# A change to a kernel

A Trainium2 kernel in Tile. Each change is traced through the code before it is run; then its result is given, and at the end why.

## The inputs

The reference program's inputs, by name, type and shape:

~~~text
x: float32 [32, 128, 512]
cond_1024: float32 [32, 512]
L0_cond_ln_g: float32 [512]
L0_cond_ln_b: float32 [512]
L0_cond_Wg: float32 [512, 512]
L0_cond_bg: float32 [512]
L0_cond_Wb: float32 [512, 512]
L0_cond_bb: float32 [512]
L0_cond_Wqkv: float32 [1536, 512]
L0_cond_bqkv: float32 [1536]
L0_cond_Wp: float32 [512, 512]
L0_cond_bp: float32 [512]
L0_cond_W1: float32 [2048, 512]
L0_cond_b1: float32 [2048]
L0_cond_W2: float32 [512, 2048]
L0_cond_b2: float32 [512]
L1_cond_norm1_w: float32 [512]
L1_cond_film1_w: float32 [512, 1024]
L1_cond_film1_b: float32 [1024]
L1_cond_q_w: float32 [512, 512]
L1_cond_q_b: float32 [512]
L1_cond_k_w: float32 [512, 512]
L1_cond_k_b: float32 [512]
L1_cond_v_w: float32 [512, 512]
L1_cond_v_b: float32 [512]
L1_cond_proj_w: float32 [512, 512]
L1_cond_proj_b: float32 [512]
L1_cond_norm2_w: float32 [512]
L1_cond_film2_w: float32 [512, 1024]
L1_cond_film2_b: float32 [1024]
L1_cond_mlp_w1: float32 [512, 2048]
L1_cond_mlp_b1: float32 [2048]
L1_cond_mlp_w2: float32 [2048, 512]
L1_cond_mlp_b2: float32 [512]
~~~

## The kernel

This version passes the check below. Lines that stand in the diff are not repeated here, as marked.

~~~python
from contextlib import ExitStack
import concourse.bass as bass
import concourse.tile as tile
from concourse import mybir
from concourse.bass import ts
# ... lines 6 to 11 stand in the diff
B, N, D = 32, 128, 512
P = 128
KC = D // P
HEADS, HD = 16, 32
F = 4 * D
FC = F // P
G = 4
NG = B // G
# ... lines 20 to 445 stand in the diff
    nc = bacc.Bacc("TRN2", target_bir_lowering=False, num_devices=1)
    arrays, args = {}, []
    for name, v in feeds.items():
        v = np.ascontiguousarray(v)
        arrays[f"in_{name}"] = v
        args.append(
            nc.dram_tensor(
                f"in_{name}", v.shape, mybir.dt.from_np(v.dtype), kind="ExternalInput"
            ).ap()
        )
    args.append(nc.dram_tensor("out_dram", (B * N, D), FP, kind="ExternalOutput").ap())
    with tile.TileContext(nc) as tc:
        cond_seq_kernel(tc, *args)
    r = run_bass_kernel_spmd(nc, [arrays], core_ids=[0])
    return r.results[0]["out_dram"].reshape(B, N, D)
~~~

## The check

Each version is built for the chip and then run in the instruction-level simulator with its race detector on. The run must end, and the outputs must be finite and agree with the reference within bounds. A version can fail by a data race, a semaphore race, a deadlock, NaN or inf, wrong values, a read of memory that it has not written, or a refusal by the build. The simulator fills memory that was never written with NaN and refuses most reads of bytes that still belong to an earlier tile. Tile gives a tile its slot at its first write; tiles of one tag take their slots in the order in which the code first writes them, while other ready work may be reordered; a deadlock over slots is found when the kernel is built.

## Change 1, to the kernel above

~~~diff
--- before.py
+++ after.py
@@ -6,6 +6,9 @@
 from concourse.masks import make_identity
 from concourse._compat import with_exitstack
 FP = mybir.dt.float32
+FR = mybir.dt.float32r
+HP = mybir.dt.float16
+BF = mybir.dt.bfloat16
 AF = mybir.ActivationFunctionType
 ALU = mybir.AluOpType
 AX = mybir.AxisListType
@@ -20,426 +23,484 @@
 EPS_LN = 1e-5
 EPS_RMS = 1e-6
 ISD = float(D) ** -0.5
-(C_BQ0, C_BK0, C_BG, C_BB, C_LNG, C_LNB, C_SC1, C_SH1, C_N1, C_BQ1, C_BK1,
- C_SC2, C_SH2, C_N2, C_B1) = range(0, 60, 4)
+C_BQ0, C_BK0, C_BV0, C_BQ1, C_BK1, C_BV1, C_B1 = range(0, 28, 4)
 NCOLS = C_B1 + FC
-R_BV0, R_BP0, R_BV1, R_BP1, R_B2 = range(5)
+(R_BG, R_LNG, R_LNB, R_BB, R_SC1, R_SH1, R_N1, R_SC2, R_SH2, R_N2,
+ R_BP0, R_BP1, R_B2) = range(13)
+PARTS = ((0, 0), (0, 1), (1, 0))
 @with_exitstack
 def cond_seq_kernel(ctx: ExitStack, tc, x, condT, wcond, w0, w1, wm1, wm2, cols, rows, out):
     nc = tc.nc
     ctx.enter_context(nc.allow_non_contiguous_dma(reason="broadcast rows"))
     const = ctx.enter_context(tc.tile_pool(name="const", bufs=1))
-    xp = ctx.enter_context(tc.tile_pool(name="xp", bufs=1))
-    wp = ctx.enter_context(tc.tile_pool(name="wp", bufs=8))
-    big = ctx.enter_context(tc.tile_pool(name="big", bufs=1))
-    mid = ctx.enter_context(tc.tile_pool(name="mid", bufs=5))
+    big = ctx.enter_context(tc.tile_pool(name="big", bufs=16))
+    hp = ctx.enter_context(tc.tile_pool(name="hp", bufs=2))
+    xp = ctx.enter_context(tc.tile_pool(name="xp", bufs=3))
+    pp = ctx.enter_context(tc.tile_pool(name="pp", bufs=14))
     sm = ctx.enter_context(tc.tile_pool(name="sm", bufs=4))
     dram = ctx.enter_context(tc.tile_pool(name="dram", bufs=1, space=bass.MemoryType.DRAM))
-    ps_mm = ctx.enter_context(tc.tile_pool(name="ps_mm", bufs=4, space=bass.MemoryType.PSUM))
-    ps_acc = ctx.enter_context(tc.tile_pool(name="ps_acc", bufs=4, space=bass.MemoryType.PSUM))
+    ps_mm = ctx.enter_context(tc.tile_pool(name="ps_mm", bufs=2, space=bass.MemoryType.PSUM))
+    ps_s = ctx.enter_context(tc.tile_pool(name="ps_s", bufs=2, space=bass.MemoryType.PSUM))
+    ps_e = ctx.enter_context(tc.tile_pool(name="ps_e", bufs=4, space=bass.MemoryType.PSUM))
     def mm_tile(name):
         return ps_mm.tile([P, D], FP, tag="mm", name=name)
-    def acc_tile(name):
-        return ps_acc.tile([P, D], FP, tag="acc", name=name)
-    def e_tile(name):
-        return mid.tile([P, D], FP, tag="e", name=name, bufs=6)
-    def m_tile(name):
-        return mid.tile([P, D], FP, tag="m", name=name, bufs=5)
-    def row_tile(r):
-        t = mid.tile([P, D], FP, tag="row", name=f"row{r}", bufs=3)
-        nc.sync.dma_start(out=t, in_=rows[r].partition_broadcast(P))
-        return t
+    def s_tile(name):
+        return ps_s.tile([P, D], FP, tag="s", name=name)
+    def e_bank(name):
+        return ps_e.tile([P, D], FP, tag="e", name=name)
+    def w_tile(name, dt=FR, shape=(P, KC, D)):
+        return big.tile(list(shape), dt, tag="w", name=name)
+    def p_tile(name, dt=FP, shape=(P, D)):
+        return pp.tile(list(shape), dt, tag="p", name=name)
+    def h_tile(name):
+        return xp.tile([P, D], FP, tag="h", name=name, bufs=3)
     def chunks(t, n=KC):
         return t.rearrange("p (c f) -> p c f", c=n)
+    def load(t, src):
+        nc.sync.dma_start(out=t, in_=src)
+        return t
+    def row_of(r, n=P, make=p_tile):
+        t = make(f"row{r}")
+        load(t[:n], rows[r].partition_broadcast(n))
+        return t
     ident = const.tile([P, P], FP, name="ident")
     make_identity(nc, ident)
-    neghalf = const.tile([P, G], FP, name="neghalf")
+    neghalf = const.tile([P, 1], FP, name="neghalf")
     nc.gpsimd.memset(neghalf, -0.5)
-    cT = const.tile([P, KC, B], FP, name="cT")
-    nc.sync.dma_start(out=cT, in_=condT)
-    col = const.tile([P, NCOLS], FP, name="col")
-    nc.sync.dma_start(out=col, in_=cols)
-    def colv(o, n=KC):
-        return col[:, o : o + n]
-    def colb(o):
-        return col[:, o : o + KC, None].to_broadcast([P, KC, B])
+    cT = load(const.tile([P, KC, B], FP, name="cT"), condT)
+    col = load(const.tile([P, NCOLS], FP, name="col"), cols)
+    def colb(name, o):
+        t = p_tile(name, shape=(P, KC, P))
+        nc.vector.tensor_copy(t, col[:, o : o + KC, None].to_broadcast([P, KC, P]))
+        return t
+    def split_sb(pair, sl, src):
+        hi, lo = (t[sl] for t in pair)
+        nc.vector.tensor_copy(hi, src)
+        nc.gpsimd.tensor_tensor(lo, src, hi.bitcast(FP), ALU.subtract)
+    def split_ps(pair, sl, ps):
+        hi, lo = (t[sl] for t in pair)
+        nc.scalar.copy(hi, ps)
+        nc.vector.tensor_tensor(lo, ps, hi.bitcast(FP), ALU.subtract)
+    def w_pair(name):
+        return w_tile(f"{name}h"), w_tile(f"{name}l")
+    def load_split(name, src):
+        pair = w_pair(name)
+        for k in range(KC):
+            st = load(p_tile(f"{name}s{k}"), src[:, k])
+            split_sb(pair, (slice(None), k), st)
+        return pair
+    def mm3(ps, terms):
+        n = len(terms) * len(PARTS)
+        j = 0
+        for a, b in terms:
+            for pa, pb in PARTS:
+                nc.tensor.matmul(ps, a[pa], b[pb], start=(j == 0), stop=(j == n - 1))
+                j += 1
+    def sub(pair, *sl):
+        return tuple(t[(slice(None), *sl)] for t in pair)
+    mod = [dram.tile([B, D], FP, name=f"mod{j}") for j in range(6)]
     def cond_product(j):
+        wc = load(w_tile(f"wc{j}", FP), wcond[:, j])
         ps = mm_tile(f"psc{j}")
-        psv = ps[:, : KC * B].rearrange("p (c b) -> p c b", c=KC)
-        for oc in range(KC):
-            w = e_tile(f"wc{j}_{oc}")
-            nc.sync.dma_start(out=w, in_=wcond[j, oc])
-            wv = chunks(w)
+        for k in range(KC):
+            nc.tensor.matmul(ps[:B], cT[:, k, :], wc[:, k, :], start=(k == 0), stop=(k == KC - 1))
+        return ps[:B]
+    def cond_l0():
+        g = p_tile("cg")[:B]
+        a = p_tile("ca")[:B]
+        b = p_tile("cb")[:B]
+        ps = cond_product(0)
+        nc.vector.tensor_tensor(g, ps, row_of(R_BG, B)[:B], ALU.add)
+        nc.vector.tensor_tensor(a, g, row_of(R_LNG, B)[:B], ALU.mult)
+        nc.sync.dma_start(out=mod[0], in_=a)
+        nc.vector.tensor_tensor(g, g, row_of(R_LNB, B)[:B], ALU.mult)
+        nc.vector.tensor_tensor(g, g, row_of(R_BB, B)[:B], ALU.add)
+        ps = cond_product(1)
+        nc.vector.tensor_tensor(b, ps, g, ALU.add)
+        nc.sync.dma_start(out=mod[1], in_=b)
+    def cond_l1(i, r_sc, r_sh, r_n):
+        a = p_tile(f"ca{i}")[:B]
+        b = p_tile(f"cb{i}")[:B]
+        ps = cond_product(2 + 2 * i)
+        nc.vector.scalar_tensor_tensor(a, ps, 1.0, row_of(r_sc, B)[:B], ALU.add, ALU.add)
+        nc.vector.tensor_tensor(a, a, row_of(r_n, B)[:B], ALU.mult)
+        nc.sync.dma_start(out=mod[2 + 2 * i], in_=a)
+        ps = cond_product(3 + 2 * i)
+        nc.vector.tensor_tensor(b, ps, row_of(r_sh, B)[:B], ALU.add)
+        nc.sync.dma_start(out=mod[3 + 2 * i], in_=b)
+    def mod_tile(j, b):
+        t = xp.tile([P, D], FP, tag="ab", name=f"mod{j}_{b}", bufs=4)
+        return load(t, mod[j][b].partition_broadcast(P))
+    xs = [[x[ts(b, P), :] for b in range(B)]]
+    for n in range(2):
+        xs.append([dram.tile([P, D], FP, name=f"xs{n}_{b}") for b in range(B)])
+    def load_x(layer, b, tag="x"):
+        t = xp.tile([P, D], FP, tag=tag, name=f"{tag}{layer}_{b}", bufs=3)
+        return load(t, xs[layer][b])
+    def stats_of(name, t, kind):
+        st = sm.tile([P, 6], FP, tag="st", name=f"st{name}")
+        nc.vector.bn_stats(st, t)
+        mv = sm.tile([P, 2], FP, tag="mv", name=f"mv{name}")
+        nc.vector.bn_aggr(mv, st)
+        v = sm.tile([P, 1], FP, tag="v", name=f"v{name}")
+        if kind == "ln":
+            nc.vector.tensor_scalar(v, mv[:, 1:2], EPS_LN, None, ALU.add)
+        else:
+            nc.vector.scalar_tensor_tensor(
+                v, mv[:, 0:1], mv[:, 0:1], mv[:, 1:2], ALU.mult, ALU.add
+            )
+            nc.vector.tensor_scalar(v, v, EPS_RMS, None, ALU.add)
+        r = sm.tile([P, 1], FP, tag="r", name=f"r{name}")
+        nc.gpsimd.tensor_tensor(r, v, neghalf, ALU.pow)
+        return mv[:, 0:1], r
+    wu = const.tile([P, D], FP, tag="row", bufs=3, name="wu")
+    def prep(layer, g):
+        name = f"n{layer}_{g}"
+        pair = tuple(hp.tile([P, KC, D], FR, tag="hT", name=f"{name}{q}") for q in "hl")
+        full = w_tile(f"{name}f", FP) if layer == 1 else None
+        us = sm.tile([P, G], FP, tag="us", name=f"us{name}") if layer == 1 else None
+        for i in range(G):
+            b = g * G + i
+            X = load_x(layer, b)
+            m, r = stats_of(f"{name}_{i}", X, "rms" if layer else "ln")
+            sc, sh = mod_tile(2 * layer, b), mod_tile(2 * layer + 1, b)
+            h = h_tile(f"h{name}_{i}")
+            if layer == 0:
+                nc.vector.scalar_tensor_tensor(h, X, m, sc, ALU.subtract, ALU.mult)
+                nc.vector.scalar_tensor_tensor(h, h, r, sh, ALU.mult, ALU.add)
+            else:
+                nc.vector.scalar_tensor_tensor(h, X, r, sc, ALU.mult, ALU.mult)
+                nc.vector.tensor_tensor(h, h, sh, ALU.add)
+            ps = s_tile(f"pst{name}_{i}")
+            for c in range(KC):
+                nc.tensor.transpose(ps[:, ts(c, P)], h[:, ts(c, P)], ident)
+            if layer == 1:
+                junk = h_tile(f"hu{name}_{i}")
+                nc.vector.scalar_tensor_tensor(
+                    junk, h, 1.0, wu, ALU.mult, ALU.mult, accum_out=us[:, i : i + 1]
+                )
+                nc.scalar.copy(full[:, :, ts(i, P)], chunks(ps))
+            split_ps(pair, (slice(None), slice(None), ts(i, P)), chunks(ps))
+        return pair, full, us
+    row0 = const.tile([P, D], FP, tag="row", bufs=3, name="row0")
+    row1 = const.tile([P, D], FP, tag="row", bufs=3, name="row1")
+    def l0_row(wp):
+        bvb = colb("bvb0", C_BV0)
+        ps = mm_tile("psrow0")
+        for k in range(KC):
+            nc.tensor.matmul(ps, bvb[:, k], wp[:, k], start=(k == 0), stop=(k == KC - 1))
+        bp = row_of(R_BP0)
+        nc.vector.scalar_tensor_tensor(row0, ps, ISD, bp, ALU.mult, ALU.add)
+    def values0(g, hT, w):
+        vs = []
+        for i in range(G):
+            if i % 2 == 0:
+                pair = w_tile(f"v{g}_{i}", BF, (P, 2, HEADS, 3, HD))
+            v = pair[:, i % 2]
+            ps = mm_tile(f"psv{g}_{i}")
+            mm3(ps, [(sub(hT, k, ts(i, P)), sub(w, k)) for k in range(KC)])
+            psv = ps.rearrange("p (h d) -> p h d", h=HEADS)
+            nc.scalar.copy(v[:, :, 0], psv)
+            r = h_tile(f"vr{g}_{i}")
+            rv = r.rearrange("p (h d) -> p h d", h=HEADS)
+            nc.vector.tensor_tensor(rv, psv, v[:, :, 0], ALU.subtract)
+            nc.scalar.copy(v[:, :, 1], rv)
+            nc.gpsimd.tensor_tensor(v[:, :, 2], rv, v[:, :, 1], ALU.subtract)
+            vs.append(v)
+        return vs
+    def qk0(g, c, hT, wq, wk):
+        name = f"{g}_{c}"
+        res = []
+        for w, bias, nm in ((wq, C_BQ0, "q"), (wk, C_BK0, "k")):
+            ps = mm_tile(f"ps{nm}{name}")
+            mm3(ps, [(sub(w, k, ts(c, P)), sub(hT, k)) for k in range(KC)])
+            t = p_tile(f"{nm}{name}")
+            nc.scalar.activation(
+                t, ps, AF.Identity, bias=col[:, bias + c : bias + c + 1], scale=1.0
+            )
+            res.append(t)
+        return res
+    def energies(g, c, q, k):
+        name = f"{g}_{c}"
+        banks = [e_bank(f"pse{name}_{r}") for r in range(4)]
+        for i in range(G):
+            for r in range(4):
+                nc.tensor.matmul(
+                    banks[r][:, ts(i, P)],
+                    q[32 * r : 32 * r + 32, ts(i, P)],
+                    k[32 * r : 32 * r + 32, ts(i, P)],
+                    start=True, stop=True,
+                )
+        total = sm.tile([P, 4, G], FP, tag="total", name=f"total{name}")
+        eTs = []
+        for r in range(4):
+            nm = sm.tile([P, G], FP, tag="nm", name=f"nm{name}_{r}", bufs=8)
+            nc.vector.tensor_reduce(nm, chunks(banks[r]), AX.X, ALU.max, negate=True)
+            e = p_tile(f"e{name}_{r}")
+            for i in range(G):
+                nc.scalar.activation(
+                    e[:, ts(i, P)], banks[r][:, ts(i, P)], AF.Exp,
+                    bias=nm[:, i : i + 1], scale=1.0, accum_out=total[:, r, i : i + 1],
+                )
+            e2 = p_tile(f"e2{name}_{r}", HP, (P, 2, D))
+            nc.vector.tensor_copy(e2[:, 0], e)
+            nc.gpsimd.tensor_tensor(e2[:, 1], e, e2[:, 0], ALU.subtract)
+            eT = p_tile(f"eT{name}_{r}", HP, (P, 2 * G, P))
+            nc.sync.dma_start_transpose(out=eT, in_=e2.rearrange("p a f -> p (a f)"))
+            eTs.append(eT)
+        inv = sm.tile([P, 4, G], FP, tag="inv", name=f"inv{name}")
+        nc.vector.reciprocal(inv, total)
+        nc.vector.tensor_scalar(inv, inv, ISD, None, ALU.mult)
+        return eTs, inv
+    def heads_out(g, c, eTs, inv, vs, o):
+        for i in range(G):
+            name = f"{g}_{c}_{i}"
+            ps = s_tile(f"pso{name}")
+            for r in range(4):
+                v = vs[i][:, 4 * c + r].rearrange("p a d -> p (a d)")
+                for a in range(2):
+                    nc.tensor.matmul(
+                        ps[:, ts(r, 3 * HD)], eTs[r][:, a * G + i], v,
+                        start=(a == 0), stop=(a == 1),
+                    )
+            psv = ps[:, : 4 * 3 * HD].rearrange("p (r a d) -> p r a d", r=4, a=3)
+            t = sm.tile([P, 4, HD], FP, tag="ot", name=f"ot{name}", bufs=2)
+            nc.scalar.copy(t, psv[:, :, 1])
+            nc.vector.tensor_tensor(t, psv[:, :, 2], t, ALU.add)
+            nc.vector.tensor_tensor(t, psv[:, :, 0], t, ALU.add)
+            nc.gpsimd.tensor_tensor(
+                o[:, i, ts(c, P)].rearrange("p (r d) -> p r d", r=4), t,
+                inv[:, :, i : i + 1].to_broadcast([P, 4, HD]), ALU.mult,
+            )
+    def l0_end(g, i, o, w):
+        b = g * G + i
+        ps = s_tile(f"psot{b}")
+        for c in range(KC):
+            nc.tensor.transpose(ps[:, ts(c, P)], o[:, i, ts(c, P)], ident)
+        oT = tuple(p_tile(f"oT{b}{q}", FR) for q in "hl")
+        split_ps(oT, (slice(None),), ps)
+        ps = mm_tile(f"psp{b}")
+        mm3(ps, [(sub(oT, ts(k, P)), sub(w, k)) for k in range(KC)])
+        X = load_x(0, b, "xe")
+        nc.gpsimd.tensor_tensor(X, X, row0, ALU.add)
+        nc.vector.tensor_tensor(X, ps, X, ALU.add)
+        m, r = stats_of(f"e{b}", X, "ln")
+        sc, sh = mod_tile(0, b), mod_tile(1, b)
+        t = h_tile(f"te{b}")
+        nc.vector.scalar_tensor_tensor(t, X, m, sc, ALU.subtract, ALU.mult)
+        nc.gpsimd.tensor_tensor(X, X, sh, ALU.add)
+        nc.vector.scalar_tensor_tensor(X, t, r, X, ALU.mult, ALU.add)
+        nc.sync.dma_start(out=xs[1][b], in_=X)
+    def layer0(g, h, w, between):
+        hT = h[0]
+        wq, wk, wv, wp = w
+        o = w_tile(f"o{g}", FP)
+        q, k = qk0(g, 0, hT, wq, wk)
+        vs = values0(g, hT, wv)
+        es = []
+        for c in range(KC):
+            es.append(energies(g, c, q, k))
+            if c + 1 < KC:
+                q, k = qk0(g, c + 1, hT, wq, wk)
+            else:
+                nxt = between()
+            if c:
+                heads_out(g, c - 1, *es[c - 1], vs, o)
+        heads_out(g, KC - 1, *es[KC - 1], vs, o)
+        for i in range(G):
+            l0_end(g, i, o, wp)
+        return nxt
+    cq = const.tile([P, KC], FP, name="cq")
+    def l1_weights():
+        wqT, wkT, wvT, wp = (load(w_tile(f"w1r{j}", FP), w1[:, j]) for j in range(4))
+        pairs = []
+        for nm, a, bb in (("m", wqT, wkT), ("vp", wvT, wp)):
+            pair = w_pair(f"w1{nm}")
+            for c in range(KC):
+                ps = mm_tile(f"ps{nm}{c}")
+                for k in range(KC):
+                    nc.tensor.matmul(
+                        ps, a[:, k, ts(c, P)], bb[:, k], start=(k == 0), stop=(k == KC - 1)
+                    )
+                split_ps(pair, (slice(None), c), ps)
+            pairs.append(pair)
+        ps = mm_tile("pscq")
+        for c in range(KC):
             for k in range(KC):
                 nc.tensor.matmul(
-                    psv[:, oc, :], wv[:, k, :], cT[:, k, :],
+                    ps[:, c : c + 1], wkT[:, k, ts(c, P)], col[:, C_BQ1 + k : C_BQ1 + k + 1],
                     start=(k == 0), stop=(k == KC - 1),
                 )
-        return psv
-    A0 = const.tile([P, KC, B], FP, name="A0")
-    B0 = const.tile([P, KC, B], FP, name="B0")
-    def cond_l0():
-        gam = m_tile("gam")[:, : KC * B].rearrange("p (c b) -> p c b", c=KC)
-        tmpc = m_tile("tmpc")[:, : KC * B].rearrange("p (c b) -> p c b", c=KC)
-        psg = cond_product(0)
-        nc.vector.tensor_tensor(gam, psg, colb(C_BG), ALU.add)
-        nc.vector.tensor_tensor(A0, gam, colb(C_LNG), ALU.mult)
-        nc.vector.tensor_tensor(tmpc, gam, colb(C_LNB), ALU.mult)
-        psb = cond_product(1)
-        nc.vector.tensor_tensor(B0, psb, colb(C_BB), ALU.add)
-        nc.vector.tensor_tensor(B0, B0, tmpc, ALU.add)
-    ab_dram = dram.tile([2, B, D], FP, name="ab_dram")
-    def cond_l0_rows():
-        for i, src in ((0, A0), (1, B0)):
-            ps = mm_tile(f"psr{i}")
+        nc.vector.tensor_copy(cq, ps[:, :KC])
+        for nm, o, w in (("wu", C_BK1, wqT), ("row1", C_BV1, wp)):
+            bb = colb(f"b{nm}", o)
+            ps = mm_tile(f"ps{nm}")
+            for k in range(KC):
+                nc.tensor.matmul(ps, bb[:, k], w[:, k], start=(k == 0), stop=(k == KC - 1))
+            if nm == "wu":
+                nc.vector.tensor_copy(wu, ps)
+            else:
+                nc.vector.tensor_tensor(row1, ps, row_of(R_BP1), ALU.add)
+        return pairs
+    def layer1(g, h, w, between):
+        hT, full, us = h
+        wm, wvp = w
+        T = []
+        for c in range(KC):
+            ps = mm_tile(f"psT{g}_{c}")
+            mm3(ps, [(sub(wm, k, ts(c, P)), sub(hT, k)) for k in range(KC)])
+            t = p_tile(f"T{g}_{c}")
+            nc.scalar.activation(t, ps, AF.Identity, bias=cq[:, c : c + 1], scale=1.0)
+            T.append(t)
+        vs = []
+        for i in range(G):
+            ps = mm_tile(f"psV{g}_{i}")
+            mm3(ps, [(sub(hT, k, ts(i, P)), sub(wvp, k)) for k in range(KC)])
+            v = tuple(p_tile(f"V{g}_{i}{q}", FR) for q in "hl")
+            split_ps(v, (slice(None),), ps)
+            vs.append(v)
+        ps = e_bank(f"pss{g}")
+        for i in range(G):
             for c in range(KC):
-                nc.tensor.transpose(ps[:B, ts(c, P)], src[:, c, :], ident)
-            r = m_tile(f"abrow{i}")
-            nc.vector.tensor_copy(r[:B], ps[:B])
-            nc.sync.dma_start(out=ab_dram[i], in_=r[:B])
-    S = [const.tile([P, KC, B], FP, name=f"S{i}") for i in range(2)]
-    H = [const.tile([P, KC, B], FP, name=f"H{i}") for i in range(2)]
-    def cond_l1(i, c_sc, c_sh, c_n):
-        pss = cond_product(2 + 2 * i)
-        nc.vector.tensor_tensor(S[i], pss, colb(c_sc), ALU.add)
-        nc.vector.tensor_scalar(S[i], S[i], 1.0, None, ALU.add)
-        nc.vector.tensor_tensor(S[i], S[i], colb(c_n), ALU.mult)
-        psh = cond_product(3 + 2 * i)
-        nc.vector.tensor_tensor(H[i], psh, colb(c_sh), ALU.add)
-    X = [xp.tile([P, D], FP, name=f"X{b}", tag=f"X{b}") for b in range(B)]
-    def load_x(g):
-        for b in range(g * G, g * G + G):
-            nc.sync.dma_start(out=X[b], in_=x[ts(b, P), :])
-    def load_w(src, name, q):
-        t = wp.tile([P, KC, D], FP, tag="w", name=f"{name}{q}")
-        nc.sync.dma_start(out=t, in_=src[:, q])
-        return t
-    def rstd_of(v, n, name):
-        r = sm.tile([P, G], FP, tag="rstd", name=name)
-        nc.gpsimd.tensor_tensor(r[:, :n], v[:, :n], neghalf[:, :n], ALU.pow)
-        return r
-    def stats_of(b, mv):
-        st = sm.tile([P, 6], FP, tag="st", name=f"st{b}")
-        nc.vector.bn_stats(st, X[b])
-        nc.vector.bn_aggr(mv, st)
-    def prep(kind, g, row):
-        name = f"{kind}{g}"
-        mv = sm.tile([P, G, 2], FP, tag="mv", name=f"mv{name}")
-        for i in range(G):
-            stats_of(g * G + i, mv[:, i, :])
-        v = sm.tile([P, G], FP, tag="v", name=f"v{name}")
-        if kind == "a":
-            nc.vector.tensor_scalar(v, mv[:, :, 1], EPS_LN, None, ALU.add)
-        else:
-            nc.vector.tensor_tensor(v, mv[:, :, 0], mv[:, :, 0], ALU.mult)
-            nc.vector.tensor_tensor(v, v, mv[:, :, 1], ALU.add)
-            nc.vector.tensor_scalar(v, v, EPS_RMS, None, ALU.add)
-        r = rstd_of(v, G, f"r{name}")
-        sc, sh = {"a": (A0, B0), "b": (S[0], H[0]), "c": (S[1], H[1])}[kind]
-        hT = big.tile([P, KC, D], FP, tag="hT", name=f"hT{name}", bufs=2)
-        for i in range(G):
-            b = g * G + i
-            xn = m_tile(f"xn{name}_{i}")
-            if kind == "a":
-                nc.vector.tensor_scalar(
-                    xn, X[b], mv[:, i, 0:1], r[:, i : i + 1], ALU.subtract, ALU.mult
+                nc.tensor.matmul(
+                    ps[:, ts(i, P)], T[c][:, ts(i, P)], full[:, c, ts(i, P)],
+                    start=(c == 0), stop=(c == KC - 1),
                 )
-            else:
-                nc.vector.tensor_scalar(xn, X[b], r[:, i : i + 1], None, ALU.mult)
-            nc.gpsimd.tensor_tensor(X[b], X[b], row, ALU.add)
-            ps = mm_tile(f"pst{name}_{i}")
-            for c in range(KC):
-                nc.tensor.transpose(ps[:, ts(c, P)], xn[:, ts(c, P)], ident)
-            for c in range(KC):
-                if c % 2:
-                    nc.scalar.activation(
-                        hT[:, c, ts(i, P)], ps[:, ts(c, P)], AF.Identity,
-                        bias=sh[:, c, b : b + 1], scale=sc[:, c, b : b + 1],
-                    )
-                else:
-                    nc.vector.tensor_scalar(
-                        hT[:, c, ts(i, P)], ps[:, ts(c, P)],
-                        sc[:, c, b : b + 1], sh[:, c, b : b + 1], ALU.mult, ALU.add,
-                    )
-        return hT
-    def proj_T(dst, w, hT, bias, name):
-        for oc in range(KC):
-            ps = mm_tile(f"{name}_{oc}")
-            for k in range(KC):
-                nc.tensor.matmul(
-                    ps, w[:, k, ts(oc, P)], hT[:, k, :], start=(k == 0), stop=(k == KC - 1)
-                )
-            if oc % 2:
-                nc.vector.tensor_scalar(dst[:, oc, :], ps, bias[:, oc : oc + 1], None, ALU.add)
-            else:
-                nc.scalar.activation(
-                    dst[:, oc, :], ps, AF.Identity, bias=bias[:, oc : oc + 1], scale=1.0
-                )
-    def qk(w, hT, c_q, c_k, name):
-        qT = big.tile([P, KC, D], FP, tag="qT", name=f"qT{name}")
-        kT = big.tile([P, KC, D], FP, tag="kT", name=f"kT{name}")
-        proj_T(qT, w[0], hT, colv(c_q), f"psq{name}")
-        proj_T(kT, w[1], hT, colv(c_k), f"psk{name}")
-        return qT, kT
-    def values(w, hT, row, name):
-        vs = []
-        for i in range(G):
-            ps = mm_tile(f"psv{name}_{i}")
-            for k in range(KC):
-                nc.tensor.matmul(
-                    ps, hT[:, k, ts(i, P)], w[2][:, k, :], start=(k == 0), stop=(k == KC - 1)
-                )
-            v = mid.tile([P, D], FP, tag="val", name=f"val{name}_{i}", bufs=4)
-            nc.vector.tensor_tensor(v, ps, row, ALU.add)
-            vs.append(v)
-        return vs
-    def out_proj(w, oT, b, name):
-        ps = mm_tile(f"psp{name}")
-        for k in range(KC):
-            nc.tensor.matmul(
-                ps, oT[:, ts(k, P)], w[3][:, k, :], start=(k == 0), stop=(k == KC - 1)
-            )
-        nc.vector.tensor_tensor(X[b], ps, X[b], ALU.add)
-    def energies(qT, kT, i, name):
-        banks = [acc_tile(f"pse{name}_{r}") for r in range(4)]
-        for c in range(KC):
-            for r in range(4):
-                nc.tensor.matmul(
-                    banks[r][:, ts(c, P)],
-                    qT[32 * r : 32 * r + 32, c, ts(i, P)],
-                    kT[32 * r : 32 * r + 32, c, ts(i, P)],
-                    start=True, stop=True,
-                )
-        total = sm.tile([P, HEADS], FP, tag="total", name=f"total{name}")
-        es = []
-        for r in range(4):
-            nm = sm.tile([P, KC], FP, tag="nm", name=f"nm{name}_{r}", bufs=8)
-            nc.vector.tensor_reduce(nm, chunks(banks[r]), AX.X, ALU.max, negate=True)
-            e = e_tile(f"e{name}_{r}")
-            for c in range(KC):
-                h = 4 * c + r
-                nc.scalar.activation(
-                    e[:, ts(c, P)], banks[r][:, ts(c, P)], AF.Exp,
-                    bias=nm[:, c : c + 1], scale=1.0, accum_out=total[:, h : h + 1],
-                )
-            es.append(e)
-        return es, total
-    def transposed(e, name, make, on_act=False):
-        ps = mm_tile(f"ps{name}")
-        for c in range(KC):
-            nc.tensor.transpose(ps[:, ts(c, P)], e[:, ts(c, P)], ident)
-        t = make(name)
-        if on_act:
-            nc.scalar.copy(t, ps)
-        else:
-            nc.vector.tensor_copy(t, ps)
-        return t
-    def heads_out(es, total, vs, i, name):
-        inv = sm.tile([P, HEADS], FP, tag="inv", name=f"inv{name}")
-        nc.vector.reciprocal(inv, total)
-        nc.vector.tensor_scalar(inv, inv, ISD, None, ALU.mult)
-        ps = mm_tile(f"pso{name}")
-        for r in range(4):
-            aT = es[r]
-            for c in range(KC):
-                h = 4 * c + r
-                nc.tensor.matmul(
-                    ps[:, ts(h, HD)], aT[:, ts(c, P)], vs[i][:, ts(h, HD)],
-                    start=True, stop=True,
-                )
-        o = m_tile(f"o{name}")
-        nc.vector.tensor_tensor(
-            o.rearrange("p (h d) -> p h d", h=HEADS),
-            ps.rearrange("p (h d) -> p h d", h=HEADS),
-            inv[:, :, None].to_broadcast([P, HEADS, HD]),
-            ALU.mult,
-        )
-        return o
-    def l0_end(b):
-        at = mid.tile([P, D], FP, tag="ab", name=f"At{b}", bufs=3)
-        nc.sync.dma_start(out=at, in_=ab_dram[0, b].partition_broadcast(P))
-        bt = mid.tile([P, D], FP, tag="ab", name=f"Bt{b}", bufs=3)
-        nc.sync.dma_start(out=bt, in_=ab_dram[1, b].partition_broadcast(P))
-        mv = sm.tile([P, 2], FP, tag="mv2", name=f"mve{b}")
-        stats_of(b, mv)
-        v = sm.tile([P, G], FP, tag="v", name=f"ve{b}")
-        nc.vector.tensor_scalar(v[:, :1], mv[:, 1:2], EPS_LN, None, ALU.add)
-        r = rstd_of(v, 1, f"re{b}")
-        t = m_tile(f"te{b}")
-        nc.vector.scalar_tensor_tensor(t, X[b], mv[:, 0:1], at, ALU.subtract, ALU.mult)
-        nc.gpsimd.tensor_tensor(X[b], X[b], bt, ALU.add)
-        nc.vector.scalar_tensor_tensor(X[b], t, r[:, 0:1], X[b], ALU.mult, ALU.add)
-    def step_a(g, hT, w, row_v, between):
-        name = f"a{g}"
-        qT, kT = qk(w, hT, C_BQ0, C_BK0, name)
-        cur = energies(qT, kT, 0, f"{name}_0")
-        vs = values(w, hT, row_v, name)
         nxt = between()
-        for i in range(G):
-            b = g * G + i
-            es, total = cur
-            es = [transposed(e, f"aT{b}_{r}", e_tile) for r, e in enumerate(es)]
-            if i + 1 < G:
-                cur = energies(qT, kT, i + 1, f"{name}_{i + 1}")
-            o = heads_out(es, total, vs, i, f"{name}_{i}")
-            oT = transposed(o, f"oTa{b}", m_tile)
-            out_proj(w, oT, b, f"{name}_{i}")
-            l0_end(b)
-        return nxt
-    def step_b(g, hT, w, row_v, between):
-        name = f"b{g}"
-        qT, kT = qk(w, hT, C_BQ1, C_BK1, name)
-        ps = acc_tile(f"pss{name}")
-        for i in range(G):
-            for k in range(KC):
-                nc.tensor.matmul(
-                    ps[:, ts(i, P)], qT[:, k, ts(i, P)], kT[:, k, ts(i, P)],
-                    start=(k == 0), stop=(k == KC - 1),
-                )
-        vs = values(w, hT, row_v, name)
-        nm = sm.tile([P, G], FP, tag="nm", name=f"nm{name}", bufs=8)
-        nc.vector.tensor_reduce(nm, chunks(ps), AX.X, ALU.max, negate=True)
+        nm = sm.tile([P, G], FP, tag="nm", name=f"nm1_{g}", bufs=8)
+        nc.vector.tensor_reduce(nm, chunks(ps), AX.X, ALU.max)
+        nc.vector.tensor_tensor(nm, nm, us, ALU.add)
+        nc.vector.tensor_tensor(nm, us, nm, ALU.subtract)
         nc.vector.tensor_scalar(nm, nm, ISD, None, ALU.mult)
-        total = sm.tile([P, G], FP, tag="total", name=f"total{name}")
-        e = e_tile(f"e{name}")
+        total = sm.tile([P, G], FP, tag="total", name=f"total1_{g}")
+        e = p_tile(f"e1_{g}")
         for i in range(G):
             nc.scalar.activation(
                 e[:, ts(i, P)], ps[:, ts(i, P)], AF.Exp,
                 bias=nm[:, i : i + 1], scale=ISD, accum_out=total[:, i : i + 1],
             )
-        inv = sm.tile([P, G], FP, tag="inv", name=f"inv{name}")
+        inv = sm.tile([P, G], FP, tag="inv", name=f"inv1_{g}")
         nc.vector.reciprocal(inv, total)
-        for i in range(G):
-            nc.vector.tensor_scalar(
-                e[:, ts(i, P)], e[:, ts(i, P)], inv[:, i : i + 1], None, ALU.mult
-            )
-        nxt = between()
-        aT = transposed(e, f"aT{name}", e_tile)
+        nc.vector.tensor_tensor(
+            chunks(e), chunks(e), inv[:, :, None].to_broadcast([P, G, P]), ALU.mult
+        )
+        pst = s_tile(f"psaT{g}")
+        for i in range(G):
+            nc.tensor.transpose(pst[:, ts(i, P)], e[:, ts(i, P)], ident)
+        aT = tuple(p_tile(f"aT{g}{q}", FR) for q in "hl")
+        split_ps(aT, (slice(None),), pst)
         for i in range(G):
             b = g * G + i
-            pso = acc_tile(f"pso{name}_{i}")
-            for c in range(KC):
-                nc.tensor.matmul(
-                    pso[:, ts(c, P)], vs[i][:, ts(c, P)], aT[:, ts(i, P)],
-                    start=True, stop=True,
-                )
-            oT = m_tile(f"oTb{b}")
-            nc.scalar.copy(oT, pso)
-            out_proj(w, oT, b, f"{name}_{i}")
+            ps = e_bank(f"pso1_{b}")
+            mm3(ps, [(sub(aT, ts(i, P)), vs[i])])
+            X = load_x(1, b, "xe")
+            nc.gpsimd.tensor_tensor(X, X, row1, ALU.add)
+            nc.vector.tensor_tensor(X, ps, X, ALU.add)
+            nc.sync.dma_start(out=xs[2][b], in_=X)
         return nxt
-    def step_c(g, hT, wa, wb, between):
-        name = f"c{g}"
+    def layer2(g, h, wa, wb, row2, between):
+        hT = h[0]
         def hidden(f):
-            ps = mm_tile(f"psh{name}_{f}")
-            for k in range(KC):
-                nc.tensor.matmul(
-                    ps, wa[f // 4][:, k, ts(f % 4, P)], hT[:, k, :],
-                    start=(k == 0), stop=(k == KC - 1),
-                )
-            u = e_tile(f"u{name}_{f}")
+            ps = mm_tile(f"psh{g}_{f}")
+            mm3(ps, [(sub(wa[f // 4], k, ts(f % 4, P)), sub(hT, k)) for k in range(KC)])
+            u = h_tile(f"u{g}_{f}")
             nc.scalar.activation(u, ps, AF.Gelu, bias=col[:, C_B1 + f : C_B1 + f + 1], scale=1.0)
-            return u
+            pair = tuple(p_tile(f"u{g}_{f}{q}", FR) for q in "hl")
+            split_sb(pair, (slice(None),), u)
+            return pair
+        us = [hidden(0), hidden(1)]
+        accs = [e_bank(f"acc{g}_{i}") for i in range(G)]
         nxt = None
-        us = [hidden(0), hidden(1)]
-        accs = [acc_tile(f"acc{name}_{i}") for i in range(G)]
         for f in range(FC):
             if f + 2 < FC:
                 us.append(hidden(f + 2))
-            if f == FC // 2:
+            elif f + 2 == FC:
                 nxt = between()
             for i in range(G):
-                nc.tensor.matmul(
-                    accs[i], us[f][:, ts(i, P)], wb[f // 4][:, f % 4, :],
-                    start=(f == 0), stop=(f == FC - 1),
-                )
+                for j, (pa, pb) in enumerate(PARTS):
+                    nc.tensor.matmul(
+                        accs[i], us[f][pa][:, ts(i, P)], wb[f // 4][pb][:, f % 4, :],
+                        start=(f == 0 and j == 0), stop=(f == FC - 1 and j == len(PARTS) - 1),
+                    )
         for i in range(G):
             b = g * G + i
-            nc.vector.tensor_tensor(X[b], accs[i], X[b], ALU.add)
-            nc.sync.dma_start(out=out[ts(b, P), :], in_=X[b])
+            X = load_x(2, b, "xe")
+            nc.gpsimd.tensor_tensor(X, X, row2, ALU.add)
+            nc.vector.tensor_tensor(X, accs[i], X, ALU.add)
+            nc.sync.dma_start(out=out[ts(b, P), :], in_=X)
         return nxt
     cond_l0()
-    load_x(0)
-    wA = [load_w(w0, "wA", q) for q in range(4)]
-    row_a = row_tile(R_BV0), row_tile(R_BP0)
-    cond_l0_rows()
-    hT = prep("a", 0, row_a[1])
-    load_x(1)
-    wB = [load_w(w1, "wB", q) for q in range(4)]
-    for g in range(2, NG):
-        load_x(g)
-    nxt_rows = {}
+    h = prep(0, 0)
+    wA = [load_split(f"w0{n}", w0[:, j]) for j, n in enumerate("qkv")]
+    wp0 = load(w_tile("w0praw", FP), w0[:, 3])
+    pair = w_pair("w0p")
+    for k in range(KC):
+        split_sb(pair, (slice(None), k), wp0[:, k])
+    wA.append(pair)
+    l0_row(wp0)
+    wB = None
     for g in range(NG):
         def between(g=g):
-            if g + 1 < NG:
-                return prep("a", g + 1, row_a[1])
-            nxt_rows["b"] = row_tile(R_BV1), row_tile(R_BP1)
-            return prep("b", 0, nxt_rows["b"][1])
-        hT = step_a(g, hT, wA, row_a[0], between)
+            return prep(0, g + 1) if g + 1 < NG else prep(1, 0)
+        h = layer0(g, h, wA, between)
         if g == 0:
-            cond_l1(0, C_SC1, C_SH1, C_N1)
-            cond_l1(1, C_SC2, C_SH2, C_N2)
-    wC = [load_w(wm1, "wC", q) for q in range(4)]
-    row_b = nxt_rows["b"]
+            cond_l1(0, R_SC1, R_SH1, R_N1)
+            cond_l1(1, R_SC2, R_SH2, R_N2)
+            wB = l1_weights()
+    wC = [load_split(f"w2a{q}", wm1[:, q]) for q in range(4)]
     for g in range(NG):
         def between(g=g):
-            if g + 1 < NG:
-                return prep("b", g + 1, row_b[1])
-            nxt_rows["c"] = row_tile(R_B2)
-            return prep("c", 0, nxt_rows["c"])
-        hT = step_b(g, hT, wB, row_b[0], between)
-    wD = [load_w(wm2, "wD", q) for q in range(4)]
+            return prep(1, g + 1) if g + 1 < NG else prep(2, 0)
+        h = layer1(g, h, wB, between)
+    row2 = load(const.tile([P, D], FP, tag="row", bufs=3, name="row2"), rows[R_B2].partition_broadcast(P))
+    wD = [load_split(f"w2b{q}", wm2[:, q]) for q in range(4)]
     for g in range(NG):
         def between(g=g):
-            return prep("c", g + 1, nxt_rows["c"]) if g + 1 < NG else None
-        hT = step_c(g, hT, wC, wD, between)
+            return prep(2, g + 1) if g + 1 < NG else None
+        h = layer2(g, h, wC, wD, row2, between)
 def kernel(**inputs):
     import numpy as np
     import concourse.bacc as bacc
     from concourse.bass_utils import run_bass_kernel_spmd
     a = {k: np.asarray(v) for k, v in inputs.items()}
-    def by_parts(w):
+    def by_parts(*ws):
+        w = np.concatenate(ws, axis=1)
         k, m = w.shape
-        return np.ascontiguousarray(
-            w.reshape(k // P, P, m // D, D).transpose(1, 2, 0, 3)
-        )
+        return w.reshape(k // P, P, m // D, D).transpose(1, 2, 0, 3)
     def chunked(v):
         return v.reshape(-1, P).T
     wqkv = a["L0_cond_Wqkv"].reshape(D, 3, D)
     bqkv = a["L0_cond_bqkv"].reshape(D, 3)
-    f1w, f2w = a["L1_cond_film1_w"], a["L1_cond_film2_w"]
     f1b, f2b = a["L1_cond_film1_b"], a["L1_cond_film2_b"]
-    wcond = np.stack(
-        [a["L0_cond_Wg"].T, a["L0_cond_Wb"].T, f1w[:, :D], f1w[:, D:], f2w[:, :D], f2w[:, D:]]
-    )
-    wcond = wcond.reshape(6, KC, P, KC, P).transpose(0, 3, 2, 1, 4).reshape(6, KC, P, D)
-    w0 = np.concatenate([wqkv[:, 0].T, wqkv[:, 1].T, wqkv[:, 2].T, a["L0_cond_Wp"].T], axis=1)
-    w1 = np.concatenate(
-        [a["L1_cond_q_w"], a["L1_cond_k_w"], a["L1_cond_v_w"], a["L1_cond_proj_w"]], axis=1
-    )
-    wm2 = a["L1_cond_mlp_w2"].reshape(4, KC, P, D).transpose(2, 0, 1, 3)
     cols = np.concatenate(
         [
             chunked(v)
             for v in (
-                bqkv[:, 0], bqkv[:, 1], a["L0_cond_bg"], a["L0_cond_bb"],
-                a["L0_cond_ln_g"], a["L0_cond_ln_b"],
-                f1b[:D], f1b[D:], a["L1_cond_norm1_w"], a["L1_cond_q_b"], a["L1_cond_k_b"],
-                f2b[:D], f2b[D:], a["L1_cond_norm2_w"], a["L1_cond_mlp_b1"],
+                bqkv[:, 0], bqkv[:, 1], bqkv[:, 2],
+                a["L1_cond_q_b"], a["L1_cond_k_b"], a["L1_cond_v_b"], a["L1_cond_mlp_b1"],
             )
         ],
         axis=1,
     )
     rows = np.stack(
-        [bqkv[:, 2], a["L0_cond_bp"], a["L1_cond_v_b"], a["L1_cond_proj_b"], a["L1_cond_mlp_b2"]]
+        [
+            a["L0_cond_bg"], a["L0_cond_ln_g"], a["L0_cond_ln_b"], a["L0_cond_bb"],
+            f1b[:D], f1b[D:], a["L1_cond_norm1_w"], f2b[:D], f2b[D:], a["L1_cond_norm2_w"],
+            a["L0_cond_bp"], a["L1_cond_proj_b"], a["L1_cond_mlp_b2"],
+        ]
     )
     feeds = {
         "x": a["x"].reshape(B * N, D),
         "condT": a["cond_1024"].reshape(B, KC, P).transpose(2, 1, 0),
-        "wcond": wcond,
-        "w0": by_parts(w0),
-        "w1": by_parts(w1),
+        "wcond": by_parts(
+            a["L0_cond_Wg"].T, a["L0_cond_Wb"].T, a["L1_cond_film1_w"], a["L1_cond_film2_w"]
+        ),
+        "w0": by_parts(wqkv[:, 0].T, wqkv[:, 1].T, wqkv[:, 2].T, a["L0_cond_Wp"].T),
+        "w1": by_parts(
+            a["L1_cond_q_w"].T, a["L1_cond_k_w"].T, a["L1_cond_v_w"].T, a["L1_cond_proj_w"]
+        ),
         "wm1": by_parts(a["L1_cond_mlp_w1"]),
-        "wm2": wm2,
+        "wm2": a["L1_cond_mlp_w2"].reshape(4, KC, P, D).transpose(2, 0, 1, 3),
         "cols": cols,
         "rows": rows,
     }
~~~

### Trace

1. Hunks in order. Imports add FR, HP, BF. Column and row indices are renumbered (7 column blocks, 13 rows). Pools become `big` 16, `hp` 2, `xp`, `pp` 14, and PSUM 2+2+4. Helpers split fp32 into float32r pairs (`split_sb`, `split_ps`, `mm3`). Conditioning becomes row tiles spilled to DRAM `mod`; X spills to `xs`. `prep`, layer 0 (DMA transpose, fp16/bf16 value product), layer 1 (merged weights) and layer 2 are rewritten. The driver and host packing change.

2. Space, in bytes per partition. `big` 16×8192 = 131072; `hp` 2×8192 = 16384; `xp` (h 3, ab 4, x 3, xe 3) 13×2048 = 26624; `pp` 14×2048 = 28672. Const: 512 + 512 + 160 + 6144, and `neghalf` and `cq` at 32 each when padded, 7392. `sm` padded to 32: st, mv, v, r, us 128 each, total 256, nm 256, inv 256, ot 1024, so 2432. Sum 212576, against 208 KiB = 212992. The earlier version by the same count: 65536 + 65536 + 32768 + 43008 + 4416 + 1408 = 212672. The new total is smaller. PSUM is 2+2+4 = 8 banks of 2 KiB, exactly full.

3. Do the 16 `w` slots deadlock? Start: wc0, wc1 come and go; wA takes 6, `w0praw` 1, the last pair 2, so 9, then 8. Layer 0 adds `o` and two `v` tiles. After g=0 those three are free; each `wc` takes one; `l1_weights` takes 4 raw and 4 pair tiles: 8+8 = 16. The raw tiles then go, leaving 12. Trip g=1: 12+3 = 15. Trip g=4: `v4_0` can take the sixteenth, and `v4_2` needs a slot from g=3, whose readers all precede it in code. Trip g=7: 8+4+3 and `full` for `prep(1, 0)` = 16. Next wC needs 8 after wA dies: 4+1+8 = 13. wD after wB dies: 8+8 = 16. No tile waits for a reader coded after it.

4. Do the 14 `p` slots deadlock? Layer 0, c=1, r=3: four eT of c=0, three eT of c=1, then e, e2, eT: at most 10. `qk0(g, 2)` before `heads_out(g, 0)`: 4+4+2 = 10. Layer 1: T 4, V 8 = 12; T dies in the scores, before `e` takes one and `aT` two. Layer 2 holds three hidden pairs, 6. These fit.

5. `hT` has two slots, one pair. Is it still read when `between()` writes the next pair? Layer 0: the last `qk0(g, 3)` is issued at c=2, `between()` at c=3, and `values0` is earlier. Layer 1 reads it in T and V before `nxt = between()`. Layer 2: `hidden(15)` comes at f=13 and `elif f + 2 == FC` at f=14. Closed by those positions. The `row` tag holds wu, row0, row1, row2 in three slots: row2 is written after layer 1, when row0's last reader in `l0_end` is past.

6. PSUM groups. `energies` puts row tile r in its own bank `banks[r]`, each matmul complete by itself, so the Trainium skill's PSUM rule on different row tiles in one bank is kept. `heads_out` closes the two-part group of r before r+1 starts; `first_mm` clears bits, not data. `pscq` and `pss` also finish one column range before the next. The accumulators of layer 2 have a bank each.

7. Engine legality. Every `nc.gpsimd.tensor_tensor` operand is in SBUF; `split_ps` uses ScalarE and VectorE. VectorE takes only one PSUM tensor input: in `psv[:, :, 2], t` the other is SBUF. Both operands of `mm3` are FR tiles, written as FR by copies or subtractions. `eTs` fp16 against `v` bf16 mixes two 2-byte types; the Trainium skill does not say that this is refused.

8. Transpose: `in_` is [128, 1024] fp16, `out` [128, 8, 128]. The Trainium skill's DMA page wants a HWDGE queue, 2-byte data, an SBUF destination and partitions in 16s; all hold. All transposes come from `nc.sync`, so there is one transposing stream. Block a·4+i is e part a of batch i, matching `eTs[r][:, a * G + i]`, with keys on partitions as the contraction needs.

9. Is precision kept? e is at most 1, its fp16 residual leaves an error near 2^-25. v has three bf16 parts; `psv` parts 1, 2, 0 are summed. Columns `4 * c + r` match q rows 32r of chunk c and output columns `ts(c, P)`. `inv` holds ISD over the total. The value bias is dropped from v and returns as ISD·(bv·Wp)+bp in `row0`; the softmax rows sum to one, so this is equal.

10. Layer 1 algebra. Host sends q, k, v transposed. `pair m` is Wq·Wkᵀ with input rows on chunk c; T adds `cq` = Wk·bq. The bk term is constant over keys and cancels; `us` is added to the max and subtracted again, so nm is minus the max, then times ISD. `vp` is Wv·Wp and `row1` = bv·Wp + bp. After normalisation, `aT` times V plus row1 is the old projection.

11. Conditioning. g = ps+bg, a = g·ln_g, b = ps+g·ln_b+bb, as the old A0, B0. `cond_l1` gives (ps+1+sc)·n to mod[2], mod[4] and shifts to mod[3], mod[5]; `prep` reads `2 * layer`. `wcond[:, j]` order is Wg, Wb, film1 halves, film2 halves, matching j. Column order and `C_B1` = 24 match the host list.

12. Who writes what is read? `prep(1, 0)` runs in g=7: mod[2], mod[3] and wu come from g=0, xs[1][0..3] from `l0_end` at g=0. `prep(2, 0)` reads xs[2][0..3] from layer 1 g=0. `o` is filled for every i and c before its transposes. `row_of(r, B)` loads 32 partitions and only `[:B]` is read. DRAM tiles go through Tile, which orders their writers and readers.

13. Repeated names such as `mod0_0` and `row0` occur; the old code already repeated `st{b}`, and slots follow tags.

14. Weighing: no printed line yields a fault. The riskiest new access is the DMA transpose into `eT`, closed by its 3-D block order and single queue; the residual risk is a builder rule on the mixed types or float32r. A pass is expected.

Verdict before the run: it passes the check (chance of passing: 77 in 100).

### Result

The version passed the check.

## Why change 1 passed

A near version was refused by the build:

~~~text
ValueError: Not enough space for pool "pp" with 32 kb per partition, max_allocated=0 in MemoryType.SB. There was 28.625 kb per partition left
  Pool allocated at kernel.py:39
  line 519, in kernel: cond_seq_kernel(tc, *args)
~~~

From that version to this one:

~~~diff
--- before.py
+++ after.py
@@ -37,5 +37,5 @@
     hp = ctx.enter_context(tc.tile_pool(name="hp", bufs=2))
     xp = ctx.enter_context(tc.tile_pool(name="xp", bufs=3))
-    pp = ctx.enter_context(tc.tile_pool(name="pp", bufs=16))
+    pp = ctx.enter_context(tc.tile_pool(name="pp", bufs=14))
     sm = ctx.enter_context(tc.tile_pool(name="sm", bufs=4))
     dram = ctx.enter_context(tc.tile_pool(name="dram", bufs=1, space=bass.MemoryType.DRAM))
@@ -154,5 +154,5 @@
         nc.gpsimd.tensor_tensor(r, v, neghalf, ALU.pow)
         return mv[:, 0:1], r
-    wu = const.tile([P, D], FP, name="wu")
+    wu = const.tile([P, D], FP, tag="row", bufs=3, name="wu")
     def prep(layer, g):
         name = f"n{layer}_{g}"
@@ -183,6 +183,6 @@
             split_ps(pair, (slice(None), slice(None), ts(i, P)), chunks(ps))
         return pair, full, us
-    row0 = const.tile([P, D], FP, name="row0")
-    row1 = const.tile([P, D], FP, name="row1")
+    row0 = const.tile([P, D], FP, tag="row", bufs=3, name="row0")
+    row1 = const.tile([P, D], FP, tag="row", bufs=3, name="row1")
     def l0_row(wp):
         bvb = colb("bvb0", C_BV0)
@@ -265,5 +265,5 @@
                     )
             psv = ps[:, : 4 * 3 * HD].rearrange("p (r a d) -> p r a d", r=4, a=3)
-            t = sm.tile([P, 4, HD], FP, tag="ot", name=f"ot{name}", bufs=4)
+            t = sm.tile([P, 4, HD], FP, tag="ot", name=f"ot{name}", bufs=2)
             nc.scalar.copy(t, psv[:, :, 1])
             nc.vector.tensor_tensor(t, psv[:, :, 2], t, ALU.add)
@@ -453,5 +453,5 @@
             return prep(1, g + 1) if g + 1 < NG else prep(2, 0)
         h = layer1(g, h, wB, between)
-    row2 = load(const.tile([P, D], FP, name="row2"), rows[R_B2].partition_broadcast(P))
+    row2 = load(const.tile([P, D], FP, tag="row", bufs=3, name="row2"), rows[R_B2].partition_broadcast(P))
     wD = [load_split(f"w2b{q}", wm2[:, q]) for q in range(4)]
     for g in range(NG):
~~~

The tightest spot is SBUF space. The message gives 28.625 kb left at `pp` in the near version, 29312 bytes. Before `pp` stand `const` 9440 (four separate 2048-byte rows), `big` 131072, `hp` 16384 and `xp` 26624, padding tiles to 32 bytes: 183520. So the builder has about 212832 bytes to give, an inference, and sixteen `pp` slots (32768) were refused.

Here `wu`, `row0`, `row1` and `row2` share three slots by `tag="row", bufs=3`, so 31360 is left. `bufs=14` takes 28672, leaving 2688, and `sm` takes 2432 with `ot` at `bufs=2`. The slack is 256. By this count each of the three cuts is needed: four rows leave 640 for `sm`, fifteen slots also leave 640, and `ot` at 4 makes `sm` 3456. Those three variants are not run.

The cuts stay live-safe. `row2` is first written after layer 1, when the last reader of `row0`, in `l0_end`, is past. The counted peak of live `p` tiles is 12, in layer 1. The deciding rule, that pools must fit what is left, comes from the message.

The trace in hindsight. The forecast was right. Step 2 decided it, with step 4 showing that 14 slots suffice and step 5 the row reuse. Step 2's sum of 212576 recounts, but its limit, "208 KiB = 212992", is too high: the message with the same padding gives 212832, so the slack is 256, not 416. Step 9's "near 2^-25" understates the bound: for e just under 1 the residual reaches 2^-12 and its fp16 rounding error 2^-24, still small. Step 14 named the transpose as the riskiest access and left a builder rule on types as the residual risk, while the near version failed on space. The pass settles, for the build and simulator, step 7's mixed fp16 and bf16 operands and the block order that step 8 assumed without a page stating it; it settles nothing for the chip.

To carry over. When a rewrite resizes pools near the SBUF limit, add every pool in bytes against what the builder really leaves, then check that each reduced slot count still covers the peak of live tiles and that a shared tag's late tile is first written after an earlier one's last read.
